# A change to a kernel

A Trainium2 kernel in raw Bass. Each change is traced through the code before it is run; then its result is given, and at the end why.

## The inputs

The reference program's inputs, by name, type and shape:

~~~text
x: float32 [128, 64, 256]
cond_2048: float32 [128, 512]
L0_cond_W_in: float32 [1024, 256]
L0_cond_W_conv: float32 [512, 1, 4]
L0_cond_b_conv: float32 [512]
L0_cond_ln_g: float32 [512]
L0_cond_ln_b: float32 [512]
L0_cond_W_xproj: float32 [48, 512]
L0_cond_W_dt: float32 [16, 16]
L0_cond_b_dt: float32 [16]
L0_cond_A_log: float32 [16]
L0_cond_D: float32 [512]
L0_cond_W_out: float32 [256, 512]
L1_cond_q_weight: float32 [256, 256]
L1_cond_k_weight: float32 [256, 256]
L1_cond_v_weight: float32 [256, 256]
L1_cond_w_weight: float32 [256, 256]
L1_cond_u_weight: float32 [256, 256]
~~~

## The kernel

This version passes the check below. Parts that the changes do not touch are left out, as marked.

~~~python
from contextlib import ExitStack
import concourse.bass as bass
from concourse import mybir
F32 = mybir.dt.float32
BF16 = mybir.dt.bfloat16
ALU = mybir.AluOpType
ACT = mybir.ActivationFunctionType
AX_X = mybir.AxisListType.X
ds = bass.ds
def mamba_attention_kernel(nc, x, cond, W_in, W_conv, b_conv, ln_g, ln_b, W_xproj, W_dt, b_dt, A_log, D,
                           W_out, q_w, k_w, v_w, w_w, u_w, out):
    B, S, DM = x.shape
    DI = W_conv.shape[0]
    DS = A_log.shape[0]
    TAPS = W_conv.shape[2]
    P = 128
    TOK = 2 * S
    PAIRS = 8
    TPP = B // 2 // PAIRS
    MC = DI // P
    KC = DM // P
# ... lines 22 to 24 left out
    STEPS = 8
    SLICES = S // STEPS
    HALF = STEPS // 2
    PARTS = 3
# ... lines 29 to 33 left out
    with ctx:
        def sb(name, shape, dt=F32):
            return ctx.enter_context(nc.sbuf_tensor(name, shape, dt))
        def pb(name, shape=(P, 512), dt=F32):
            return ctx.enter_context(nc.psum_tensor(name, list(shape), dt))
        def sem(name):
# ... lines 40 to 50 stand in the diff
        eps = sb("eps", [P, 2])
        WinT = sb("WinT", [P, KC, 2 * DI])
        WoutT = sb("WoutT", [P, MC, DM])
        WxT = sb("WxT", [P, MC, NPROJ])
        L1T = sb("L1T", [P, 5, KC, DM])
        condT = sb("condT", [P, MC, B])
# ... lines 57 to 72 stand in the diff
        st_x = stage[0:NPROJ, 5632:6144]
        st_dt = sb("st_dt", [DS, DI])
        sq_l1 = stage[:, 0:2560].rearrange("p (w k o) -> p w k o", w=5, k=KC)
        sq_cond = stage[:, 2560:3072].rearrange("p (m b) -> p m b", m=MC)
        a_x = sb("a_x", [P, DM])
        a_xT = sb("a_xT", [P, KC, TOK])
# ... lines 79 to 86 stand in the diff
        a_mv = sb("a_mv", [P, 2])
        a_ve = sb("a_ve", [P, 1])
        a_nmu = sb("a_nmu", [P, 1])
        a_nb = sb("a_nb", [P, 1])
        a_rs = sb("a_rs", [P, 1])
        a_z = sb("a_z", [P, DI])
        a_xg = sb("a_xg", [P, DI])
        a_xn = sb("a_xn", [P, DI])
        a_r1 = sb("a_r1", [P, DI])
        a_parts = sb("a_parts", [P, PARTS, DI], BF16)
# ... lines 97 to 106 stand in the diff
        rp = [sb(f"rp_{r}", [P, S]) for r in range(2)]
# ... lines 108 to 128 stand in the diff
        c_mv = sb("c_mv", [P, 2])
        c_ve = sb("c_ve", [P, 1])
        c_nmu = sb("c_nmu", [P, 1])
        c_nb = sb("c_nb", [P, 1])
        c_rs = sb("c_rs", [P, 1])
        c_z = sb("c_z", [P, DM])
        c_zT = sb("c_zT", [P, KC, TOK])
# ... lines 136 to 148 left out
        c_f2 = sb("c_f2", [P, DM])
        c_out = sb("c_out", [P, DM])
        ps_x = [[pb(f"ps_x_{r}_{h}") for h in range(2)] for r in range(2)]
        ps_y = pb("ps_y")
# ... lines 153 to 176 stand in the diff
                which, count = item.split(":")
                eng.sem_inc(s[which], int(count))
        TILES = PAIRS * TPP
        A_LEAD = TPP + 1
        C1_LAG = TPP
# ... lines 182 to 218 left out
                           L1T[:, w, :, :].rearrange("p k o -> p (k o)")))
        groups.append(([(m * P, cond_nat[:, m * P:(m + 1) * P]) for m in range(MC)],
                       condT[:, :, :].rearrange("p m b -> p (m b)")))
# ... lines 222 to 227 stand in the diff
        o_tok = out.rearrange("b t c -> (b t) c")
        @block.sync
        def _(sp):
            sp.dma_start(st_in, W_in.rearrange("(c p) i -> p c i", p=P)).then_inc(s["w_ld"], 16)
            sp.dma_start(st_out, W_out.rearrange("(c p) i -> p c i", p=P)).then_inc(s["w_ld"], 16)
            for w, src in enumerate((q_w, k_w, v_w, w_w, u_w)):
                sp.dma_start(st_l1[:, w], src.rearrange("(c p) i -> p c i", p=P)).then_inc(s["w_ld"], 16)
            sp.dma_start(cond_nat[:, :], cond).then_inc(s["w_ld"], 16)
# ... lines 236 to 243 stand in the diff
            sp.dma_start(b_row[:, :], ln_b.partition_broadcast(P)).then_inc(s["w_cst"], 16)
            for j in range(TPP):
                sp.dma_start(a_col[j * DS:(j + 1) * DS, 0:1], A_log.unsqueeze(1),
# ... lines 247 to 254 stand in the diff
            sp.dma_start(row_dram[:, 0:DM], cond_nat[:, 0:DM]).then_inc(s["w_row"], 16)
            sp.wait_ge(s["w_dpow"], 1)
            sp.dma_start(row_dram[:, DM:3 * DM], dco[:, 3:5, :].rearrange("p w o -> p (w o)")).then_inc(s["w_row"], 16)
            sp.wait_ge(s["w_row"], 32)
# ... lines 259 to 265 stand in the diff
                if A:
                    a = sl + A_LEAD
                    na = a + 1
                    sp.wait_ge(s["a_xTp"], na + 1)
                    sp.dma_start(a_x[:, :], x_tok[ds((a + 1) % TILES * TOK, TOK), :]).then_inc(s["a_ld"], 16)
                if C1:
                    c = sl - C1_LAG
                    sp.wait_ge(s["c_xTp"], c + 1)
# ... lines 274 to 281 stand in the diff
                    for r in range(2):
                        sp.dma_start(c_wu[r * S:(r + 1) * S, :, :].rearrange("p w o -> p (w o)"),
                                     row_dram[ds(c * 2 + r, 1), DM:3 * DM].to_broadcast([S, 2 * DM]))\
                            .then_inc(s["c_ld_wu"], 16)
# ... lines 286 to 296 left out
                if A:
                    sp.wait_ge(s["a_p3"], na + 1)
                    sp.wait_ge(s["a_p2"], na + 1)
                    for r in range(2):
                        for q in range(PARTS):
                            sp.dma_start(xs_dram[ds(a // TPP * SLICES, SLICES), r, ds(a % TPP + q * TPP, 1), :, :]
# ... lines 303 to 310 stand in the diff
                                     a_bcT[:, r * S:(r + 1) * S]).then_inc(s["a_st"], 16)
                if B_:
                    load_xs(sl + 2, (sl + 1) % TILES, 1)
                if C2:
# ... lines 315 to 320 stand in the diff
                sp.wait_ge(s["a_st"], stored)
                for r in range(2):
                    for k in range(3):
                        sp.dma_start(raw[r][:, k, :],
                                     bct_dram[ds(i, 1), r].rearrange("o j (k d) t -> k (o j) d t", k=3)[k])\
                            .then_inc(s["b_ld_raw"], 16)
                if isinstance(i, int) and i == 0:
                    for h in range(2):
                        load_xs(1, 0, h)
            run(sp, slice_, before_scan)
# ... lines 331 to 336 stand in the diff
        def _(pool):
# ... lines 338 to 376 stand in the diff
                pool.tensor_tensor(a_ve[:, :], a_mv[:, 1:2], eps[:, 0:1], ALU.add).then_inc(s["a_ve"], 1)
                pool.tensor_tensor(a_nmu[:, :], a_mv[:, 0:1], neg_one[:, :], ALU.mult).then_inc(s["a_nmu"], 1)
                pool.wait_ge(s["a_ve"], n + 1)
                pool.wait_ge(s["a_z"], n)
                pool.tensor_tensor(a_rs[:, :], a_ve[:, :], half_pow[:, 0:1], ALU.pow).then_inc(s["a_rs"], 1)
                pool.wait_ge(s["a_nmu"], n + 1)
                pool.wait_ge(s["a_rs"], n + 1)
                pool.tensor_tensor(a_nb[:, :], a_rs[:, :], a_nmu[:, :], ALU.mult).then_inc(s["a_nb"], 1)
            def a_affine(n):
                pool.wait_ge(s["a_z"], n + 1)
# ... lines 387 to 392 stand in the diff
            def a_split(n):
                pool.wait_ge(s["a_p1"], n + 1)
                pool.wait_ge(s["a_p2"], n)
                pool.tensor_tensor(a_r1[:, :], a_xn[:, :], a_parts[:, 0, :], ALU.subtract).then_inc(s["a_r1"], 1)
                pool.wait_ge(s["a_ss"], n + 1)
                pool.wait_ge(s["a_nm"], n)
                pool.tensor_tensor(a_nrm[:, 0:1], a_ss[:, :], half_pow[:, 1:2], ALU.pow).then_inc(s["a_nr"], 1)
                pool.wait_ge(s["a_p2"], n + 1)
                pool.wait_ge(s["a_st"], 144 * n)
# ... lines 402 to 418 stand in the diff
                pool.wait_ge(s["c_z"], n)
                pool.tensor_tensor(c_xm[:, :], c_x1[:, :], c_s1[:, :], ALU.mult).then_inc(s["c_xm"], 1)
# ... lines 421 to 437 left out
            def slice_(i, j, A, B_, C1, C2):
                sl = i * SLICES + j
                na, n1, n2 = sl + A_LEAD + 1, sl - C1_LAG + 1, sl - C2_LAG + 1
                if C2:
                    c_style(n2)
                    c_norm(n2)
                if A:
# ... lines 445 to 463 stand in the diff
                    pe.wait_ge(s["w_ev"], g - 1)
                for at, src in moves:
                    mm = pe.transpose(banks[g % 2][:, at:at + P], src, ident[:, :])
                mm.then_inc(s["w_tp"], 1)
            pe.wait_ge(s["w_cst"], W_CONSTS * 16)
# ... lines 469 to 477 left out
            for w in range(5):
# ... lines 479 to 484 left out
                else:
                    dst = (ps_x[0][1], ps_x[1][0])[w - 3]
                    for k in range(KC):
                        mm = pe.matmul(dst[:, 0:DM], sq_cond[:, KC + k, :], sq_l1[:, w, k, :],
                                       start=(k == 0), stop=(k == KC - 1))
# ... lines 490 to 497 stand in the diff
                for k in range(KC):
                    mm = pe.transpose(ps_a[:, k * TOK:(k + 1) * TOK], a_x[:, k * P:(k + 1) * P], ident[:, :])
                mm.then_inc(s["a_xTp"], 1)
            def a_project_in(n):
                pe.wait_ge(s["a_xT"], n + 1)
# ... lines 503 to 532 left out
            def a_transpose_bc(n):
                pe.wait_ge(s["a_bc"], 2 * n + 2)
                pe.transpose(ps_a[:, 0:TOK], a_bc[:, :], ident[:, :]).then_inc(s["a_bcTp"], 1)
            def spread(sl, t, r):
                h, tt = t // HALF, t % HALF
# ... lines 538 to 557 stand in the diff
                for k in range(KC):
                    mm = pe.transpose(ps_c1[:, k * TOK:(k + 1) * TOK], c_x[:, k * P:(k + 1) * P], ident[:, :])
# ... lines 560 to 574 stand in the diff
                for k in range(KC):
                    mm = pe.transpose(ps_c1[:, k * TOK:(k + 1) * TOK], c_z[:, k * P:(k + 1) * P], ident[:, :])
                mm.then_inc(s["c_zTp"], 1)
            def c_project_qv(n):
                pe.wait_ge(s["c_zT"], n + 1)
# ... lines 580 to 628 left out
            def c_project_wu(n):
# ... lines 630 to 634 left out
                mm.then_inc(s["c_fin"], 1)
            def slice_(i, j, A, B_, C1, C2):
                sl = i * SLICES + j
                na, n1, n2 = sl + A_LEAD + 1, sl - C1_LAG + 1, sl - C2_LAG + 1
                for t in range(STEPS):
# ... lines 640 to 648 stand in the diff
                    if t == 1:
                        if A:
# ... lines 651 to 674 left out
                    if t == 6:
                        if C2:
                            c_weigh_v(n2)
                        if C1:
                            c_project_gate(n1)
                        if A:
                            a_transpose_xn(na)
# ... lines 682 to 687 stand in the diff
                            c_project_out(n1)
                        if C2:
                            c_project_wu(n2)
# ... lines 691 to 698 stand in the diff
            give_head_start(act, "act")
            banks = (ps_c1, ps_c2)
            for g, (_, dst) in enumerate(groups):
                act.wait_ge(s["w_tp"], g + 1)
                act.activation(dst, banks[g % 2][:, :], ACT.Copy).then_inc(s["w_ev"], 1)
# ... lines 704 to 711 left out
            act.wait_ge(s["w_ev"], NG + 2)
            act.activation(stage[:, 0:2560], L1T[:, :, :, :].rearrange("p w k o -> p (w k o)"), ACT.Square)\
                .then_inc(s["w_sq"], 1)
            act.activation(stage[:, 2560:3072], condT[:, :, :].rearrange("p m b -> p (m b)"), ACT.Square)\
# ... lines 716 to 722 stand in the diff
                act.activation(a_xT[:, :, :].rearrange("p k t -> p (k t)"), ps_a[:, 0:KC * TOK], ACT.Copy)\
                    .then_inc(s["a_xT"], 1)
# ... lines 725 to 735 left out
            def a_first_part(n):
# ... lines 737 to 741 left out
                act.activation(a_th[:, :], a_xn[:, :], ACT.Square, accum_out=a_ss[:, :]).then_inc(s["a_ss"], 1)
            def a_second_part(n):
                act.wait_ge(s["a_r1"], n + 1)
# ... lines 745 to 751 stand in the diff
            def a_take_bcT(n):
                act.wait_ge(s["a_bcTp"], n + 1)
                act.wait_ge(s["a_st"], 144 * n)
# ... lines 755 to 767 stand in the diff
                act.activation(c_xT[:, :, :].rearrange("p k t -> p (k t)"), ps_c1[:, 0:KC * TOK], ACT.Copy)\
                    .then_inc(s["c_xT"], 1)
            def c_tanh(n):
# ... lines 771 to 776 stand in the diff
                act.activation(c_z[:, :], c_xm[:, :], ACT.Identity, bias=c_nb[:, :], scale=c_rs[:, :])\
                    .then_inc(s["c_z"], 1)
            def c_take_zT(n):
                act.wait_ge(s["c_zTp"], n + 1)
# ... lines 781 to 821 left out
            def slice_(i, j, A, B_, C1, C2):
                sl = i * SLICES + j
                na, n1, n2 = sl + A_LEAD + 1, sl - C1_LAG + 1, sl - C2_LAG + 1
# ... lines 825 to 846 left out
                if C1:
                    c_tanh(n1)
                if A:
                    a_take_xnT(na)
# ... lines 851 to 889 stand in the diff
                dve.tensor_tensor(a_xr[:, :, :, TAPS - 1:PADT],
                                  ps_a[:, :].rearrange("p (m r t) -> p m r t", m=MC, r=2),
                                  condT[:, :, ds(a * 2, 2)].unsqueeze(3).to_broadcast([P, MC, 2, S]), ALU.add)\
                    .then_inc(s["a_xr"], 1)
# ... lines 894 to 906 left out
            def a_scale_b(n):
                dve.wait_ge(s["a_nr"], n + 1)
                dve.tensor_scalar(a_nrm[:, 1:2], a_nrm[:, 0:1], 1.0, None, ALU.min).then_inc(s["a_nm"], 1)
                dve.wait_ge(s["a_proj"], n + 1)
                dve.wait_ge(s["a_nm"], n + 1)
                dve.wait_ge(s["a_bcTp"], n)
                dve.tensor_copy(a_bc[:, DS:NPROJ], ps_a[:, DS:NPROJ]).then_inc(s["a_bc"], 1)
# ... lines 914 to 920 stand in the diff
                dve.wait_ge(s["b_prep"], 14 * (i + 1) + 2)
                for r in range(2):
                    dve.tensor_tensor_scan(pr[r][:, :], ad[r][:, :], zeros[:, :], 1.0, ALU.mult, ALU.add)\
                        .then_inc(s["b_prep"], 1)
# ... lines 925 to 939 stand in the diff
                for r in range(2):
                    dve.wait_ge(s["b_spread"], 2 * step + r + 1)
                    dve.wait_ge(s["b_g"], 2 * step + r - 1 if t else 2 * step)
                    dve.scalar_tensor_tensor(gu[r][:, :], ps_x[r][t % 2][:, :],
                                             bd[r][:, ds(at, 1)], gc[r][:, (t - 1) % RING, :],
                                             ALU.mult, ALU.add).then_inc(s["b_u"], 1)
            def scan_clip(sl, at, t):
# ... lines 947 to 955 stand in the diff
                dve.scalar_tensor_tensor(c_sg[:, :], c_th[:, :], 1.0, ps_c1[:, :], ALU.add, ALU.mult)\
# ... lines 957 to 966 stand in the diff
                dve.scalar_tensor_tensor(c_x1[:, :], ps_c1[:, 0:DM], 0.5, c_x[:, :], ALU.mult, ALU.add)\
                    .then_inc(s["c_x1"], 1)
            def c_stats(n):
                dve.wait_ge(s["c_xm"], n + 1)
# ... lines 971 to 974 left out
                dve.sem_inc(s["c_seen"], 1)
# ... lines 976 to 1001 left out
            def c_demodulate(n):
# ... lines 1003 to 1005 left out
                dve.tensor_tensor(c_f[:, :, :].rearrange("p w o -> p (w o)"), ps_c2[:, :],
                                  c_wu[:, :, :].rearrange("p w o -> p (w o)"), ALU.mult).then_inc(s["c_f"], 1)
            def slice_(i, j, A, B_, C1, C2):
                sl = i * SLICES + j
                a, c2 = sl + A_LEAD, sl - C2_LAG
# ... lines 1011 to 1017 stand in the diff
                    if t == 0 and C2:
                        c_residual(n2)
                    if t == 1 and C2:
# ... lines 1021 to 1026 stand in the diff
                    if t == 2:
                        if C2:
                            c_scale_qv(c2, n2)
# ... lines 1030 to 1072 left out
~~~

## The check

Each version is built for the chip and then run in the instruction-level simulator with its race detector on. The run must end, and the outputs must be finite and agree with the reference within bounds. A version can fail by a data race, a semaphore race, a deadlock, NaN or inf, wrong values, a read of memory that it has not written, or a refusal by the build. The simulator fills memory that was never written with NaN and refuses most reads of bytes that still belong to an earlier tile.

## Change 1, to the kernel above

~~~diff
--- before.py
+++ after.py
@@ -40,11 +40,11 @@
             return ctx.enter_context(nc.semaphore(name))
         xs_dram = nc.dram_tensor("xn_parts", [PAIRS * SLICES, 2, PARTS * TPP, STEPS, DI], BF16).ap()
         bct_dram = nc.dram_tensor("b_c_dt", [PAIRS, 2, TPP, NPROJ, S], F32).ap()
-        dx_dram = nc.dram_tensor("skip_d_xn", [PAIRS * TPP, P, MC * TOK], F32).ap()
+        dx_dram = nc.dram_tensor("skip_d_xn", [PAIRS * TPP, TOK, DI], F32).ap()
+        y_dram = nc.dram_tensor("scan_out", [PAIRS, TPP, 2, S, DI], F32).ap()
         row_dram = nc.dram_tensor("style_rows", [B, 3 * DM], F32).ap()
         ident = sb("ident", [P, P])
-        sel = sb("sel", [PARTS * TPP, P], BF16)
-        band = sb("band", [PARTS * TPP, 3, P])
+        sel = sb("sel", [P, P], BF16)
         mask = sb("mask", [P, HPC])
         neg_one = sb("neg_one", [P, 1])
         half_pow = sb("half_pow", [P, 2])
@@ -57,16 +57,17 @@
         qk_scale = sb("qk_scale", [P, KC, B])
         v_scale = sb("v_scale", [P, KC, B])
         conv_w = sb("conv_w", [P, MC, TAPS])
-        d_col = sb("d_col", [P, MC])
+        d_row = sb("d_row", [P, DI])
         g_row = sb("g_row", [P, DI])
         b_row = sb("b_row", [P, DI])
         a_col = sb("a_col", [P, 2])
         bdt_col = sb("bdt_col", [NPROJ, 1])
         wdtT = sb("wdtT", [DS, DS])
-        yT = sb("yT", [P, MC, 2 * TPP, 2, S])
-        stage = yT[:, :, :, :, :].rearrange("p m u r t -> p (m u r t)")
+        stage = sb("stage", [P, 7936])
         dco = stage[:, 6144:7424].rearrange("p (w o) -> p w o", w=5)
         cond_nat = stage[:, 7424:7936]
+        dm_x = stage[:, 3072:4352]
+        dm_t = stage[:, 4352:5632]
         st_in = stage[:, 0:2048].rearrange("p (c i) -> p c i", c=8)
         st_out = stage[:, 2048:3072].rearrange("p (c i) -> p c i", c=2)
         st_l1 = stage[:, 3072:5632].rearrange("p (w c i) -> p w c i", w=5, c=2)
@@ -79,8 +80,8 @@
         PADT = S + TAPS - 1
         a_xr = sb("a_xr", [P, MC, 2, PADT])
         conv_diag = sb("conv_diag", [P, MC, TAPS, P])
-        bias_in = sb("bias_in", [P, DI])
-        ones = sb("ones", [P, P])
+        bias_in = sb("bias_in", [P, DI], BF16)
+        ones = sb("ones", [P, P], BF16)
         a_th = sb("a_th", [P, MC * TOK])
         a_xc = sb("a_xc", [P, MC, TOK])
         a_bn = sb("a_bn", [P, 6])
@@ -97,10 +98,10 @@
         a_ss = sb("a_ss", [P, 1])
         a_nrm = sb("a_nrm", [P, 2])
         a_xnT = sb("a_xnT", [P, MC, TOK])
-        a_dx = sb("a_dx", [P, MC, TOK])
+        a_dx = sb("a_dx", [P, DI])
         a_bc = sb("a_bc", [P, P])
         a_bcT = sb("a_bcT", [NPROJ, TOK])
-        xs_sb = [[sb(f"xs_{r}_{h}", [PARTS * TPP, HALF, DI], BF16) for h in range(2)] for r in range(2)]
+        xs_sb = sb("xs_sb", [P, HALF, DI], BF16)
         raw = [sb(f"raw_{r}", [P, 3, S]) for r in range(2)]
         ad = [sb(f"ad_{r}", [P, S]) for r in range(2)]
         pr = [sb(f"pr_{r}", [P, S]) for r in range(2)]
@@ -108,21 +109,26 @@
         hi = [sb(f"hi_{r}", [P, S]) for r in range(2)]
         lo = [sb(f"lo_{r}", [P, S]) for r in range(2)]
         bd = [sb(f"bd_{r}", [P, S]) for r in range(2)]
-        cp = [sb(f"cp_{r}", [P, S]) for r in range(2)]
-        cm = [sb(f"cm_{r}", [P, S, TPP]) for r in range(2)]
+        cp = sb("cp", [P, 2, S])
+        UNITS = STEPS // 2
+        cms = sb("cms", [P, 2, 2, UNITS * 40])
         RING = 4
         gu = [sb(f"gu_{r}", [P, DI]) for r in range(2)]
         gc = [sb(f"gc_{r}", [P, RING, DI]) for r in range(2)]
         zeros = sb("zeros", [P, S])
+        y_sb = sb("y_sb", [P, DI])
+        band = gc[0][:, :, :].rearrange("p k (a m) -> p (k a) m", m=P)
         c_x = sb("c_x", [P, DM])
-        c_dx = sb("c_dx", [P, MC, TOK])
+        c_dx = sb("c_dx", [P, DI])
+        c_y = sb("c_y", [P, DI])
         c_s1 = sb("c_s1", [P, DM])
         c_wu = sb("c_wu", [P, 2, DM])
         c_xT = sb("c_xT", [P, KC, TOK])
-        c_th = sb("c_th", [P, MC * TOK])
-        c_sg = sb("c_sg", [P, MC * TOK])
-        c_yd = sb("c_yd", [P, MC, TOK])
-        c_yg = sb("c_yg", [P, MC, TOK])
+        c_th = sb("c_th", [P, DI])
+        c_sg = sb("c_sg", [P, DI])
+        c_yd = sb("c_yd", [P, DI])
+        c_yg = sb("c_yg", [P, DI])
+        c_ygT = sb("c_ygT", [P, MC, TOK])
         c_x1 = sb("c_x1", [P, DM])
         c_xm = sb("c_xm", [P, DM])
         c_bn = sb("c_bn", [P, 6])
@@ -153,24 +159,24 @@
         ps_a = pb("ps_a")
         ps_c1 = pb("ps_c1")
         ps_c2 = pb("ps_c2")
-        names = """w_ld w_cst w_tp w_ev w_sq w_dp w_de w_dpow w_scale w_row w_a w_pool w_bc w_diag
+        names = """w_ld w_cst w_tp w_ev w_sq w_dp w_de w_dpow w_scale w_row w_a w_pool w_bc w_diag w_bias w_dm
             a_ld a_st a_xTp a_xT a_inp a_xr a_conv a_th a_xc a_xcT a_st1 a_seen a_mv a_nmu a_ve a_rs a_nb
             a_z a_xg a_xn a_p1 a_r1 a_p2 a_p3 a_ss a_nr a_nm a_xnTp a_xnT a_dx a_proj a_bc a_bcTp a_bcT
-            b_ld_raw b_prep b_cm b_ld_xs0 b_ld_xs1 b_spread b_u b_g b_read b_yev
-            c_ld_x c_ld_dx c_ld_s1 c_ld_wu c_xTp c_xT c_gate c_th c_sg c_yd c_yg c_wout c_x1 c_xm c_st1 c_seen
+            b_ld_raw b_prep b_cm b_ld_xs0 b_ld_xs1 b_spread b_u b_g b_read b_yev b_cms b_yst
+            c_ld_x c_ld_dx c_ld_s1 c_ld_wu c_xTp c_xT c_gate c_th c_sg c_yd c_yg c_ygTp c_ygT c_ld_y c_wout c_x1 c_xm c_st1 c_seen
             c_mv c_nmu c_ve c_rs c_nb c_z c_zTp c_zT c_qv c_q c_vs c_k c_kbd c_vd c_vTp c_vbd c_sc
             c_mx c_sub c_e c_pTp c_pT c_pv c_rc c_o c_oTp c_oT c_fin c_f c_f2 c_out c_st""".split()
         s = {n: sem(n) for n in names}
         head_start = {
-            "dve": """a_xr:1 a_xc:1 a_st1:1 a_mv:1 a_nm:1 a_bc:2 b_prep:14 b_cm:4 b_u:16 b_g:16 c_sg:1 c_yg:1
+            "dve": """a_xr:1 a_xc:1 a_st1:1 a_mv:1 a_nm:1 a_bc:2 b_prep:14 b_cm:2 b_cms:2 b_u:20 b_g:16 c_sg:1 c_yg:1
                 c_x1:1 c_st1:1 c_mv:1 c_q:1 c_vs:1 c_mx:2 c_sub:2 c_rc:1 c_o:1 c_f:1""",
             "pe": """a_xTp:1 a_inp:1 a_conv:1 a_xcT:1 a_xnTp:1 a_proj:1 a_bcTp:1 b_spread:16 b_read:16 c_xTp:1
-                c_gate:1 c_wout:1 c_zTp:1 c_qv:1 c_k:1 c_vTp:1 c_sc:2 c_pTp:2 c_pv:1 c_oTp:1 c_fin:1""",
-            "act": """a_xT:1 a_th:1 a_z:1 a_p1:1 a_ss:1 a_p2:1 a_xnT:1 a_bcT:2 b_yev:2 c_xT:1 c_th:1 c_z:1 c_zT:1
+                c_gate:1 c_ygTp:1 c_wout:1 c_zTp:1 c_qv:1 c_k:1 c_vTp:1 c_sc:2 c_pTp:2 c_pv:1 c_oTp:1 c_fin:1""",
+            "act": """a_xT:1 a_th:1 a_z:1 a_p1:1 a_ss:1 a_p2:1 a_xnT:1 a_bcT:2 b_yev:1 c_xT:1 c_th:1 c_ygT:1 c_z:1 c_zT:1
                 c_kbd:1 c_vd:1 c_vbd:1 c_e:2 c_pT:2 c_oT:1""",
             "pool": """a_nmu:1 a_ve:1 a_rs:1 a_nb:1 a_xg:1 a_xn:1 a_r1:1 a_p3:1 a_nr:1 a_dx:1 c_yd:1 c_xm:1
                 c_nmu:1 c_ve:1 c_rs:1 c_nb:1 c_f2:1 c_out:1""",
-            "sp": "a_ld:16 a_st:144 b_ld_raw:96 b_ld_xs0:32 b_ld_xs1:32 c_ld_x:16 c_ld_dx:16 c_ld_s1:32 c_ld_wu:32 c_st:16",
+            "sp": "a_ld:16 a_st:144 b_ld_raw:96 b_ld_xs0:32 b_ld_xs1:32 b_yst:64 c_ld_x:16 c_ld_dx:16 c_ld_y:16 c_ld_s1:32 c_ld_wu:32 c_st:16",
         }
         def give_head_start(eng, name):
             for item in head_start[name].split():
@@ -222,6 +228,7 @@
         NG = len(groups)
         W_LOADS = 5 + 3
         W_CONSTS = 8 + TPP
+        W_POOL = 12
         def bcast_mid(ap, n):
             return ap.unsqueeze(2).to_broadcast([ap.shape[0], ap.shape[1], n])
         x_tok = x.rearrange("b t c -> (b t) c")
@@ -236,8 +243,7 @@
             sp.dma_start(st_x, W_xproj).then_inc(s["w_cst"], 16)
             sp.dma_start(st_dt[:, :], W_xproj[2 * DS:3 * DS, :]).then_inc(s["w_cst"], 16)
             sp.dma_start(wdtT[:, :], W_dt.rearrange("a b -> b a"), allow_slow_non_contiguous=True).then_inc(s["w_cst"], 16)
-            sp.dma_start(d_col[:, :], D.rearrange("(m p) -> p m", p=P),
-                         allow_slow_non_contiguous=True).then_inc(s["w_cst"], 16)
+            sp.dma_start(d_row[:, :], D.partition_broadcast(P)).then_inc(s["w_cst"], 16)
             sp.dma_start(conv_w[:, :, :], W_conv.rearrange("(m p) o k -> p m (o k)", p=P),
                          allow_slow_non_contiguous=True).then_inc(s["w_cst"], 16)
             sp.dma_start(g_row[:, :], ln_g.partition_broadcast(P)).then_inc(s["w_cst"], 16)
@@ -247,8 +253,7 @@
                              allow_slow_non_contiguous=True).then_inc(s["w_cst"], 16)
             sp.dma_start(bdt_col[2 * DS:3 * DS, :], b_dt.unsqueeze(1),
                          allow_slow_non_contiguous=True).then_inc(s["w_cst"], 16)
-            sp.wait_ge(s["w_diag"], 1)
-            sp.dma_start(bias_in[0:1, :], b_conv.unsqueeze(0)).then_inc(s["w_bc"], 16)
+            sp.dma_start(a_xg[:, :], b_conv.partition_broadcast(P)).then_inc(s["w_bc"], 16)
             give_head_start(sp, "sp")
             sp.dma_start(a_x[:, :], x_tok[0:TOK, :]).then_inc(s["a_ld"], 16)
             sp.wait_ge(s["w_ld"], 16 * W_LOADS)
@@ -259,7 +264,9 @@
             def load_xs(sl, at, h):
                 sp.wait_ge(s["b_spread"], 2 * STEPS * sl - (1 - h) * STEPS)
                 for r in range(2):
-                    sp.dma_start(xs_sb[r][h][:, :, :], xs_dram[ds(at, 1), r, :, h * HALF:(h + 1) * HALF, :]
+                    quad = 32 * (2 * h + r)
+                    sp.dma_start(xs_sb[quad:quad + PARTS * TPP, :, :],
+                                 xs_dram[ds(at, 1), r, :, h * HALF:(h + 1) * HALF, :]
                                  .rearrange("o q t c -> (o q) t c")).then_inc(s[f"b_ld_xs{h}"], 16)
             def slice_(i, j, A, B_, C1, C2):
                 sl = i * SLICES + j
@@ -274,8 +281,11 @@
                     sp.wait_ge(s["c_x1"], c + 1)
                     sp.dma_start(c_x[:, :], x_tok[ds(c * TOK, TOK), :]).then_inc(s["c_ld_x"], 16)
                     sp.wait_ge(s["c_yd"], c + 1)
-                    sp.dma_start(c_dx[:, :, :].rearrange("p m t -> p (m t)"),
-                                 dx_dram[ds(c, 1)].rearrange("u p c -> (u p) c")).then_inc(s["c_ld_dx"], 16)
+                    sp.dma_start(c_dx[:, :], dx_dram[ds(c, 1)].rearrange("u p c -> (u p) c"))\
+                        .then_inc(s["c_ld_dx"], 16)
+                    sp.wait_ge(s["b_yst"], 64 * (SLICES * i + 1))
+                    sp.dma_start(c_y[:, :], y_dram[ds(i - 1, 1), ds(j, 1)].rearrange("i j r t c -> (i j r t) c"))\
+                        .then_inc(s["c_ld_y"], 16)
                 if C2:
                     c = sl - C2_LAG
                     sp.wait_ge(s["c_f"], c + 1)
@@ -303,8 +313,7 @@
                                          .rearrange("l o t c -> l (o t) c"),
                                          a_parts[r * S:(r + 1) * S, q, :]).then_inc(s["a_st"], 16)
                     sp.wait_ge(s["a_dx"], na + 1)
-                    sp.dma_start(dx_dram[ds(a, 1)].rearrange("u p c -> (u p) c"),
-                                 a_dx[:, :, :].rearrange("p m t -> p (m t)")).then_inc(s["a_st"], 16)
+                    sp.dma_start(dx_dram[ds(a, 1)].rearrange("u p c -> (u p) c"), a_dx[:, :]).then_inc(s["a_st"], 16)
                     sp.wait_ge(s["a_bcT"], 2 * na + 2)
                     for r in range(2):
                         sp.dma_start(bct_dram[ds(a // TPP, 1), r, ds(a % TPP, 1)].rearrange("o u k t -> (o u k) t"),
@@ -315,6 +324,14 @@
                     c = sl - C2_LAG
                     sp.wait_ge(s["c_out"], c + 2)
                     sp.dma_start(o_tok[ds(c * TOK, TOK), :], c_out[:, :]).then_inc(s["c_st"], 16)
+                if B_:
+                    sp.wait_ge(s["b_yev"], sl + 2)
+                    for v in range(2):
+                        for r in range(2):
+                            quad = 32 * (2 * v + r)
+                            sp.dma_start(y_dram[ds(i, 1), :, r, ds(j * STEPS + v, UNITS, 2), :]
+                                         .rearrange("i b u c -> u (i b) c"),
+                                         y_sb[quad:quad + 32, :]).then_inc(s["b_yst"], 16)
             def before_scan(i):
                 used, stored = sp.snap(14 * (i + 1)), sp.snap(144 * (TPP * (i + 1) + 1))
                 sp.wait_ge(s["b_prep"], used)
@@ -331,6 +348,7 @@
             sp.wait_ge(s["c_st"], 16 * (TILES + 1))
             sp.wait_ge(s["a_st"], 144 * (TILES + 1))
             sp.wait_ge(s["a_ld"], 16 * (TILES + 2))
+            sp.wait_ge(s["b_yst"], 64 * (TILES + 1))
             sp.wait_ge(s["b_ld_xs0"], 32 * (TILES + 2))
             sp.wait_ge(s["b_ld_xs1"], 32 * (TILES + 2))
         @block.gpsimd
@@ -338,39 +356,26 @@
             give_head_start(pool, "pool")
             pool.memset(ident[:, :], 0.0).then_inc(s["w_pool"], 1)
             pool.memset(mask[:, :], 1.0).then_inc(s["w_pool"], 1)
-            pool.memset(band[:, :, :], 1.0).then_inc(s["w_pool"], 1)
+            pool.memset(band, 1.0).then_inc(s["w_pool"], 1)
             pool.memset(half_pow[:, 0:1], -0.5).then_inc(s["w_pool"], 1)
             pool.memset(half_pow[:, 1:2], 0.5).then_inc(s["w_pool"], 1)
             pool.memset(eps[:, 0:1], 4e-5)
             pool.memset(eps[:, 1:2], 1e-5)
             pool.memset(neg_one[:, :], -1.0)
-            pool.memset(ones[:, :], 1.0)
-            pool.memset(bias_in[:, :], 0.0).then_inc(s["w_diag"], 1)
+            pool.memset(bias_in[:, :], 0.0).then_inc(s["w_bc"], 1)
             pool.memset(a_bc[:, :], 0.0).then_inc(s["w_bc"], 1)
             pool.wait_ge(s["w_pool"], 5)
             pool.affine_select(out=ident[:, :], in_=ident[:, :], compare_op=ALU.not_equal, fill=1.0, base=0,
                                pattern=[[-1, P]], channel_multiplier=1).then_inc(s["w_pool"], 1)
             pool.affine_select(out=mask[:, :], in_=mask[:, :], compare_op=ALU.is_ge, fill=0.0, base=0,
                                pattern=[[-HD, HPC]], channel_multiplier=1).then_inc(s["w_pool"], 1)
-            for q in range(PARTS):
-                pool.affine_select(out=band[:, q, :], in_=band[:, q, :], compare_op=ALU.is_ge, fill=0.0,
-                                   base=DS * TPP * q, pattern=[[1, P]], channel_multiplier=-DS).then_inc(s["w_pool"], 1)
-            pool.wait_ge(s["w_pool"], 10)
+            pool.affine_select(out=band, in_=band, compare_op=ALU.is_ge, fill=0.0, base=0,
+                               pattern=[[DS * TPP, P // TPP], [1, P]], channel_multiplier=-DS).then_inc(s["w_pool"], 1)
+            pool.wait_ge(s["w_pool"], 8)
             pool.affine_select(out=mask[:, :], in_=mask[:, :], compare_op=ALU.is_ge, fill=0.0, base=HD - 1,
                                pattern=[[HD, HPC]], channel_multiplier=-1).then_inc(s["w_pool"], 1)
-            for q in range(PARTS):
-                pool.affine_select(out=band[:, q, :], in_=band[:, q, :], compare_op=ALU.is_ge, fill=0.0,
-                                   base=DS - 1 - DS * TPP * q, pattern=[[-1, P]],
-                                   channel_multiplier=DS).then_inc(s["w_pool"], 1)
-            pool.wait_ge(s["w_pool"], 14)
-            pool.tensor_tensor(band[:, 0, :], band[:, 0, :], band[:, 1, :], ALU.add).then_inc(s["w_pool"], 1)
-            pool.wait_ge(s["w_pool"], 15)
-            pool.tensor_tensor(sel[:, :], band[:, 0, :], band[:, 2, :], ALU.add).then_inc(s["w_pool"], 1)
-            def demodulate():
-                pool.wait_ge(s["w_de"], 5)
-                pool.tensor_tensor(dco[:, :, :].rearrange("p w o -> p (w o)"),
-                                   dco[:, :, :].rearrange("p w o -> p (w o)"),
-                                   half_pow[:, 0:1].to_broadcast([P, 5 * DM]), ALU.pow).then_inc(s["w_dpow"], 1)
+            pool.affine_select(out=band, in_=band, compare_op=ALU.is_ge, fill=0.0, base=DS - 1,
+                               pattern=[[-DS * TPP, P // TPP], [-1, P]], channel_multiplier=DS).then_inc(s["w_pool"], 1)
             def a_norm(n):
                 pool.wait_ge(s["a_mv"], n + 1)
                 pool.wait_ge(s["a_nb"], n)
@@ -387,6 +392,7 @@
                 pool.tensor_tensor(a_xg[:, :], a_z[:, :], g_row[:, :], ALU.mult).then_inc(s["a_xg"], 1)
                 pool.wait_ge(s["a_xg"], n + 1)
                 pool.wait_ge(s["a_xnTp"], n)
+                pool.wait_ge(s["a_dx"], n)
                 pool.wait_ge(s["a_ss"], n)
                 pool.wait_ge(s["a_p1"], n)
                 pool.tensor_tensor(a_xn[:, :], a_xg[:, :], b_row[:, :], ALU.add).then_inc(s["a_xn"], 1)
@@ -402,17 +408,13 @@
                 pool.wait_ge(s["a_r1"], n + 1)
                 pool.tensor_tensor(a_parts[:, 2, :], a_r1[:, :], a_parts[:, 1, :], ALU.subtract).then_inc(s["a_p3"], 1)
             def a_skip(n):
-                pool.wait_ge(s["a_xnT"], n + 1)
                 pool.wait_ge(s["a_st"], 144 * n)
-                pool.tensor_tensor(a_dx[:, :, :], a_xnT[:, :, :], bcast_mid(d_col[:, :], TOK), ALU.mult)\
-                    .then_inc(s["a_dx"], 1)
-            def c_sum_skip(i, c, n):
+                pool.tensor_tensor(a_dx[:, :], a_xn[:, :], d_row[:, :], ALU.mult).then_inc(s["a_dx"], 1)
+            def c_sum_skip(n):
                 pool.wait_ge(s["c_ld_dx"], 16 * (n + 1))
-                pool.wait_ge(s["b_yev"], 2 * SLICES * i + 2)
+                pool.wait_ge(s["c_ld_y"], 16 * (n + 1))
                 pool.wait_ge(s["c_yg"], n)
-                pool.tensor_tensor(c_yd[:, :, :], c_dx[:, :, :],
-                                   yT[:, :, ds(c % (2 * TPP), 1)].rearrange("p m u r t -> p m (u r t)"), ALU.add)\
-                    .then_inc(s["c_yd"], 1)
+                pool.tensor_tensor(c_yd[:, :], c_dx[:, :], c_y[:, :], ALU.add).then_inc(s["c_yd"], 1)
             def c_style(n):
                 pool.wait_ge(s["c_x1"], n + 1)
                 pool.wait_ge(s["c_ld_s1"], 32 * (n + 1))
@@ -445,19 +447,18 @@
                     a_norm(na)
                     a_affine(na)
                 if C1:
-                    c_sum_skip(i, sl - C1_LAG, n1)
+                    c_sum_skip(n1)
                 if A:
                     a_split(na)
                     a_skip(na)
                 if C2:
                     c_final(n2)
-            demodulate()
             run(pool, slice_)
         @block.tensor
         def _(pe):
             give_head_start(pe, "pe")
             banks = (ps_c1, ps_c2)
-            pe.wait_ge(s["w_pool"], 16)
+            pe.wait_ge(s["w_pool"], W_POOL)
             pe.wait_ge(s["w_ld"], 16 * W_LOADS)
             for g, (moves, _) in enumerate(groups):
                 if g >= 2:
@@ -490,8 +491,8 @@
                 mm.then_inc(s["w_dp"], 1)
             pe.wait_ge(s["w_de"], 5)
             pe.wait_ge(s["w_ev"], NG + 2)
-            pe.wait_ge(s["w_diag"], 2)
-            pe.wait_ge(s["w_bc"], 17)
+            pe.wait_ge(s["w_diag"], 1)
+            pe.wait_ge(s["w_bias"], 6)
             def a_transpose_x(n):
                 pe.wait_ge(s["a_ld"], 16 * (n + 1))
                 pe.wait_ge(s["a_bcT"], 2 * n)
@@ -538,20 +539,20 @@
                 if tt == 0:
                     pe.wait_ge(s[f"b_ld_xs{h}"], 32 * (sl + 1))
                 pe.wait_ge(s["b_u"], (sl * STEPS + t) * 2 + r + 1)
-                pe.matmul(ps_x[r][t % 2][:, :], sel[:, :], xs_sb[r][h][:, tt, :], start=True, stop=True)\
-                    .then_inc(s["b_spread"], 1)
-            def read_out(i, j, t, r):
-                step = (i * SLICES + j + 1) * STEPS + t
-                pe.wait_ge(s["b_g"], step * 2 + r + 1)
-                if t == 0 and r == 0:
-                    pe.wait_ge(s["b_cm"], 4 * (i + 2))
-                    pe.wait_ge(s["b_yev"], 2 * (i * SLICES + j + 1))
-                for m in range(MC):
-                    at = ((m * 2 + r) * STEPS + t) * TPP
-                    mm = pe.matmul(ps_y[:, at:at + TPP], gc[r][:, t % RING, m * P:(m + 1) * P],
-                                   cm[r][:, ds(j * STEPS + t, 1), :].rearrange("p u b -> p (u b)"),
-                                   start=True, stop=True)
-                mm.then_inc(s["b_read"], 1)
+                quad = 32 * (2 * h + r)
+                pe.matmul(ps_x[r][t % 2][:, :], sel[quad:quad + PARTS * TPP, :], xs_sb[quad:quad + PARTS * TPP, tt, :],
+                          start=True, stop=True).then_inc(s["b_spread"], 1)
+            def read_out(sl, u):
+                if u == 0:
+                    pe.wait_ge(s["b_cms"], 2 * sl + 2)
+                    pe.wait_ge(s["b_yev"], sl)
+                pe.wait_ge(s["b_g"], (sl * STEPS + 2 * u + 2) * 2)
+                for v in range(2):
+                    for r in range(2):
+                        quad = 32 * (2 * v + r)
+                        pe.matmul(ps_y[quad:quad + 32, :], cms[:, v, r, 32 * u:32 * (u + 1)],
+                                  gc[r][:, (2 * u + v) % RING, :], start=(u == 0), stop=(u == UNITS - 1))\
+                            .then_inc(s["b_read"], 1)
             def c_transpose_x(n):
                 pe.wait_ge(s["c_ld_x"], 16 * (n + 1))
                 pe.wait_ge(s["c_pT"], 2 * n)
@@ -560,15 +561,18 @@
                 mm.then_inc(s["c_xTp"], 1)
             def c_project_gate(n):
                 pe.wait_ge(s["c_xT"], n + 1)
-                for m in range(MC):
-                    for k in range(KC):
-                        mm = pe.matmul(ps_c1[:, m * TOK:(m + 1) * TOK], WinT[:, k, DI + m * P:DI + (m + 1) * P],
-                                       c_xT[:, k, :], start=(k == 0), stop=(k == KC - 1))
+                for k in range(KC):
+                    mm = pe.matmul(ps_c1[:, :], c_xT[:, k, :], WinT[:, k, DI:2 * DI], start=(k == 0), stop=(k == KC - 1))
                 mm.then_inc(s["c_gate"], 1)
-            def c_project_out(n):
+            def c_transpose_yg(n):
                 pe.wait_ge(s["c_yg"], n + 1)
                 for m in range(MC):
-                    mm = pe.matmul(ps_c1[:, 0:DM], c_yg[:, m, :], WoutT[:, m, :], start=(m == 0), stop=(m == MC - 1))
+                    mm = pe.transpose(ps_c1[:, m * TOK:(m + 1) * TOK], c_yg[:, m * P:(m + 1) * P], ident[:, :])
+                mm.then_inc(s["c_ygTp"], 1)
+            def c_project_out(n):
+                pe.wait_ge(s["c_ygT"], n + 1)
+                for m in range(MC):
+                    mm = pe.matmul(ps_c1[:, 0:DM], c_ygT[:, m, :], WoutT[:, m, :], start=(m == 0), stop=(m == MC - 1))
                 mm.then_inc(s["c_wout"], 1)
             def c_transpose_z(n):
                 pe.wait_ge(s["c_z"], n + 1)
@@ -640,9 +644,8 @@
                     if B_:
                         spread(sl + 1, t, 0)
                         spread(sl + 1, t, 1)
-                        if t >= 1:
-                            read_out(i, j, t - 1, 0)
-                            read_out(i, j, t - 1, 1)
+                        if t in (2, 4, 6):
+                            read_out(sl + 1, t // 2 - 1)
                     if t == 0:
                         if A:
                             a_transpose_x(na)
@@ -682,6 +685,8 @@
                     if t == 7:
                         if C2:
                             c_transpose_o(n2)
+                        if C1:
+                            c_transpose_yg(n1)
                         if A:
                             a_project_bc(na)
                         if C1:
@@ -691,8 +696,7 @@
                         if A:
                             a_transpose_bc(na)
                 if B_:
-                    read_out(i, j, STEPS - 1, 0)
-                    read_out(i, j, STEPS - 1, 1)
+                    read_out(sl + 1, UNITS - 1)
             run(pe, slice_)
         @block.scalar
         def _(act):
@@ -716,7 +720,9 @@
                 .then_inc(s["w_sq"], 1)
             for w, src in enumerate((ps_a, ps_y, ps_x[0][0], ps_x[0][1], ps_x[1][0])):
                 act.wait_ge(s["w_dp"], w + 1)
-                act.activation(dco[:, w, :], src[:, 0:DM], ACT.Copy, bias=1e-8).then_inc(s["w_de"], 1)
+                act.activation(dm_x[:, w * DM:(w + 1) * DM], src[:, 0:DM], ACT.Copy, bias=1e-8).then_inc(s["w_de"], 1)
+            act.wait_ge(s["w_de"], 5)
+            act.activation(dco[:, :, :].rearrange("p w o -> p (w o)"), dm_x, ACT.Sqrt).then_inc(s["w_de"], 1)
             def a_take_xT(n):
                 act.wait_ge(s["a_xTp"], n + 1)
                 act.wait_ge(s["a_inp"], n)
@@ -745,7 +751,6 @@
                 act.activation(a_parts[:, 1, :], a_r1[:, :], ACT.Copy).then_inc(s["a_p2"], 1)
             def a_take_xnT(n):
                 act.wait_ge(s["a_xnTp"], n + 1)
-                act.wait_ge(s["a_dx"], n)
                 act.wait_ge(s["a_proj"], n)
                 act.activation(a_xnT[:, :, :].rearrange("p m t -> p (m t)"), ps_a[:, :], ACT.Copy)\
                     .then_inc(s["a_xnT"], 1)
@@ -755,13 +760,10 @@
                 act.activation(a_bcT[0:2 * DS, :], ps_a[0:2 * DS, 0:TOK], ACT.Copy).then_inc(s["a_bcT"], 1)
                 act.activation(a_bcT[2 * DS:NPROJ, :], ps_a[2 * DS:NPROJ, 0:TOK], ACT.Tanh,
                                bias=bdt_col[2 * DS:NPROJ, :]).then_inc(s["a_bcT"], 1)
-            def b_take_y(i, j):
-                act.wait_ge(s["b_read"], 2 * STEPS * (i * SLICES + j + 2) + 2 * RING)
-                for r in range(2):
-                    act.activation(yT[:, :, ds(i % 2 * TPP, TPP), r, ds(j * STEPS, STEPS)]
-                                   .rearrange("p m b t -> p m t b"),
-                                   ps_y[:, :].rearrange("p (m r t b) -> p m r t b", m=MC, r=2, t=STEPS)[:, :, r],
-                                   ACT.Copy).then_inc(s["b_yev"], 1)
+            def b_take_y(sl):
+                act.wait_ge(s["b_read"], 2 * STEPS * (sl + 1))
+                act.wait_ge(s["b_yst"], 64 * sl)
+                act.activation(y_sb[:, :], ps_y[:, :], ACT.Copy).then_inc(s["b_yev"], 1)
             def c_take_xT(n):
                 act.wait_ge(s["c_xTp"], n + 1)
                 act.wait_ge(s["c_gate"], n)
@@ -771,6 +773,11 @@
                 act.wait_ge(s["c_gate"], n + 1)
                 act.wait_ge(s["c_sg"], n)
                 act.activation(c_th[:, :], ps_c1[:, :], ACT.Tanh, scale=0.5).then_inc(s["c_th"], 1)
+            def c_take_ygT(n):
+                act.wait_ge(s["c_ygTp"], n + 1)
+                act.wait_ge(s["c_wout"], n)
+                act.activation(c_ygT[:, :, :].rearrange("p m t -> p (m t)"), ps_c1[:, :], ACT.Copy)\
+                    .then_inc(s["c_ygT"], 1)
             def c_normalise(n):
                 act.wait_ge(s["c_nb"], n + 1)
                 act.wait_ge(s["c_zTp"], n)
@@ -851,39 +858,67 @@
                     a_second_part(na)
                 if C2:
                     c_take_oT(n2)
+                if C1:
+                    c_take_ygT(n1)
                 if A:
                     a_take_bcT(na)
                 if B_:
-                    b_take_y(i, j)
+                    b_take_y(sl + 1)
             run(act, slice_)
         @block.vector
         def _(dve):
             dve.memset(a_xr[:, :, :, :], 0.0).then_inc(s["w_scale"], 1)
             dve.memset(c_vbd[:, :, :, :, :], 0.0).then_inc(s["w_scale"], 1)
-            dve.memset(gu[0][:, 0:1], 0.0).then_inc(s["b_read"], 2 * RING)
-            dve.memset(gu[1][:, 0:1], 0.0).then_inc(s["b_u"], 4)
             dve.memset(zeros[:, :], 0.0).then_inc(s["w_scale"], 1)
+            dve.memset(cms[:, :, :, :], 0.0).then_inc(s["w_scale"], 1)
+            dve.memset(ones[:, :], 1.0).then_inc(s["w_scale"], 1)
             give_head_start(dve, "dve")
-            dve.wait_ge(s["w_scale"], 3)
+            dve.wait_ge(s["w_scale"], 5)
             for a in range(2):
                 dve.memset(c_vbd[a * S:(a + 1) * S, :, :, a, HD:VW], 1.0).then_inc(s["w_scale"], 1)
             dve.wait_ge(s["w_cst"], W_CONSTS * 16)
-            dve.wait_ge(s["w_pool"], 16)
+            dve.wait_ge(s["w_pool"], W_POOL - 2)
+            dve.tensor_reduce(gc[1][:, 0, 0:P], band.rearrange("p g m -> p m g"), AX_X, ALU.add).then_inc(s["w_pool"], 1)
+            dve.wait_ge(s["w_pool"], W_POOL - 1)
+            dve.tensor_copy(sel[:, :], gc[1][:, 0, 0:P]).then_inc(s["w_pool"], 1)
             for m in range(MC):
                 for tap in range(TAPS):
                     ins = dve.tensor_scalar(conv_diag[:, m, tap, :], ident[:, :], conv_w[:, m, tap:tap + 1], None,
                                             ALU.mult)
             ins.then_inc(s["w_diag"], 1)
+            dve.wait_ge(s["w_bc"], 18)
+            dve.tensor_copy(a_parts[:, 0, :], a_xg[:, :]).then_inc(s["w_bias"], 1)
+            dve.wait_ge(s["w_bias"], 1)
+            dve.tensor_tensor(a_r1[:, :], a_xg[:, :], a_parts[:, 0, :], ALU.subtract).then_inc(s["w_bias"], 1)
+            dve.wait_ge(s["w_bias"], 2)
+            dve.tensor_copy(a_parts[:, 1, :], a_r1[:, :]).then_inc(s["w_bias"], 1)
+            dve.wait_ge(s["w_bias"], 3)
+            dve.tensor_copy(bias_in[0:1, :], a_parts[0:1, 0, :]).then_inc(s["w_bias"], 1)
+            dve.tensor_copy(bias_in[32:33, :], a_parts[32:33, 1, :]).then_inc(s["w_bias"], 1)
+            dve.tensor_tensor(bias_in[64:65, :], a_r1[64:65, :], a_parts[64:65, 1, :], ALU.subtract)\
+                .then_inc(s["w_bias"], 1)
             dve.wait_ge(s["w_a"], 1)
             dve.tensor_scalar(a_col[:, 1:2], a_col[:, 1:2], -0.01, None, ALU.mult).then_inc(s["w_scale"], 1)
-            dve.wait_ge(s["w_dpow"], 1)
+            rsq = dco[:, :, :].rearrange("p w o -> p (w o)")
+            dve.wait_ge(s["w_de"], 6)
+            dve.reciprocal(rsq, rsq).then_inc(s["w_dm"], 1)
+            for step in range(2):
+                dve.wait_ge(s["w_dm"], 4 * step + 1)
+                dve.tensor_tensor(dm_t, rsq, rsq, ALU.mult).then_inc(s["w_dm"], 1)
+                dve.wait_ge(s["w_dm"], 4 * step + 2)
+                dve.tensor_tensor(dm_t, dm_t, dm_x, ALU.mult).then_inc(s["w_dm"], 1)
+                dve.wait_ge(s["w_dm"], 4 * step + 3)
+                dve.tensor_scalar(dm_t, dm_t, -0.5, 1.5, ALU.mult, ALU.add).then_inc(s["w_dm"], 1)
+                dve.wait_ge(s["w_dm"], 4 * step + 4)
+                dve.tensor_tensor(rsq, rsq, dm_t, ALU.mult).then_inc(s["w_dm"], 1)
+            dve.wait_ge(s["w_dm"], 9)
+            dve.sem_inc(s["w_dpow"], 1)
             dve.scalar_tensor_tensor(qk_scale[:, :, :].rearrange("p c b -> p (c b)"), dco[:, 0, :], HD ** -0.5,
                                      dco[:, 1, :], ALU.mult, ALU.mult).then_inc(s["w_scale"], 1)
             dve.tensor_tensor(v_scale[:, :, :].rearrange("p c b -> p (c b)"), dco[:, 2, :],
                               condT[:, KC:2 * KC, :].rearrange("p c b -> p (c b)"), ALU.mult)\
                 .then_inc(s["w_scale"], 1)
-            dve.wait_ge(s["w_scale"], 8)
-            dve.wait_ge(s["w_bc"], 17)
+            dve.wait_ge(s["w_scale"], 10)
             def a_add_style(a, n):
                 dve.wait_ge(s["a_inp"], n + 1)
                 dve.wait_ge(s["a_conv"], n)
@@ -914,7 +949,7 @@
                 dve.tensor_scalar(a_bc[:, 0:DS], ps_a[:, 0:DS], a_nrm[:, 1:2], None, ALU.mult).then_inc(s["a_bc"], 1)
             def prep_b(i):
                 dve.wait_ge(s["b_ld_raw"], 96 * (i + 2))
-                dve.wait_ge(s["b_read"], 2 * S * i + 2 * STEPS + 2 * RING)
+                dve.wait_ge(s["b_read"], 2 * S * i + 2 * STEPS)
                 for r in range(2):
                     dve.tensor_scalar(ad[r][:, :], raw[r][:, 2, :], a_col[:, 1:2], 1.0, ALU.mult, ALU.add)\
                         .then_inc(s["b_prep"], 1)
@@ -925,15 +960,12 @@
                 dve.wait_ge(s["b_prep"], 14 * (i + 1) + 4)
                 for r in range(2):
                     dve.reciprocal(rp[r][:, :], pr[r][:, :]).then_inc(s["b_prep"], 1)
-                    dve.tensor_tensor(cp[r][:, :], raw[r][:, 1, :], pr[r][:, :], ALU.mult).then_inc(s["b_prep"], 1)
+                    dve.tensor_tensor(cp[:, r, :], raw[r][:, 1, :], pr[r][:, :], ALU.mult).then_inc(s["b_prep"], 1)
                 dve.wait_ge(s["b_prep"], 14 * (i + 1) + 8)
                 for r in range(2):
                     dve.tensor_scalar(hi[r][:, :], rp[r][:, :], CLIP, None, ALU.mult).then_inc(s["b_prep"], 1)
                     dve.tensor_scalar(lo[r][:, :], rp[r][:, :], -CLIP, None, ALU.mult).then_inc(s["b_prep"], 1)
                     dve.tensor_tensor(bd[r][:, :], raw[r][:, 0, :], rp[r][:, :], ALU.mult).then_inc(s["b_prep"], 1)
-                    dve.tensor_tensor(cm[r][:, :, :], bcast_mid(cp[r][:, :], TPP),
-                                      mask[:, :].unsqueeze(1).to_broadcast([P, S, TPP]), ALU.mult)\
-                        .then_inc(s["b_cm"], 1)
                     dve.memset(gc[r][:, RING - 1, :], 0.0).then_inc(s["b_cm"], 1)
             def scan_add(sl, at, t):
                 step = sl * STEPS + t
@@ -947,9 +979,18 @@
                 step = sl * STEPS + t
                 for r in range(2):
                     dve.wait_ge(s["b_u"], 2 * step + r + 1 + 4)
-                    dve.wait_ge(s["b_read"], 2 * step + r + 1)
+                    dve.wait_ge(s["b_read"], 2 * STEPS * sl + 4 * (t // 2) - 4)
                     dve.tensor_scalar(gc[r][:, t % RING, :], gu[r][:, :], hi[r][:, ds(at, 1)],
                                       lo[r][:, ds(at, 1)], ALU.min, ALU.max).then_inc(s["b_g"], 1)
+            def spread_c(i, j):
+                sl = i * SLICES + j + 1
+                dve.wait_ge(s["b_read"], 2 * STEPS * sl)
+                for v in range(2):
+                    dve.tensor_tensor(
+                        cms[:, v].rearrange("p r (u c) -> p r u c", c=40)[:, :, :, 0:TPP],
+                        cp[:, :, ds(j * STEPS + v, UNITS, 2)].unsqueeze(3).to_broadcast([P, 2, UNITS, TPP]),
+                        mask[:, :].unsqueeze(1).unsqueeze(1).to_broadcast([P, 2, UNITS, TPP]), ALU.mult)\
+                        .then_inc(s["b_cms"], 1)
             def c_gate_y(n):
                 dve.wait_ge(s["c_th"], n + 1)
                 dve.wait_ge(s["c_yg"], n)
@@ -957,10 +998,8 @@
                     .then_inc(s["c_sg"], 1)
                 dve.wait_ge(s["c_sg"], n + 1)
                 dve.wait_ge(s["c_yd"], n + 1)
-                dve.wait_ge(s["c_wout"], n)
-                dve.tensor_tensor(c_yg[:, :, :].rearrange("p m t -> p (m t)"),
-                                  c_yd[:, :, :].rearrange("p m t -> p (m t)"), c_sg[:, :], ALU.mult)\
-                    .then_inc(s["c_yg"], 1)
+                dve.wait_ge(s["c_ygTp"], n)
+                dve.tensor_tensor(c_yg[:, :], c_yd[:, :], c_sg[:, :], ALU.mult).then_inc(s["c_yg"], 1)
             def c_residual(n):
                 dve.wait_ge(s["c_wout"], n + 1)
                 dve.wait_ge(s["c_out"], n)
@@ -1011,7 +1050,7 @@
                 na, n1, n2 = a + 1, sl - C1_LAG + 1, c2 + 1
                 if B_:
                     dve.wait_ge(s["b_prep"], 14 * (i + 1) + 14)
-                    dve.wait_ge(s["b_cm"], 4 * (i + 2))
+                    dve.wait_ge(s["b_cm"], 2 * (i + 2))
                 for t in range(STEPS):
                     if B_:
                         scan_add(sl + 1, j * STEPS + t, t)
@@ -1021,6 +1060,8 @@
                         c_stats(n2)
                     if B_:
                         scan_clip(sl + 1, j * STEPS + t, t)
+                    if t == 0 and B_:
+                        spread_c(i, j)
                     if t == 1:
                         if A:
                             a_add_style(a, na)
~~~

### Trace

1. Hunks in order.
- DRAM: dx_dram becomes [64,TOK,DI]; y_dram is new.
- SBUF: band moves into gc[0]; sel becomes [P,P]; d_col becomes d_row; stage stands alone (7936), with dm_x and dm_t; bias_in and ones are BF16; xs_sb is one tile in quadrants; cm becomes cms; y_sb, c_y and c_ygT are added.
- Semaphores: w_bias, w_dm, b_cms, b_yst, c_ygTp, c_ygT, c_ld_y, with new head starts.
- SP: b_conv goes into a_xg; xs loads go by quadrant; c_y is loaded; y is stored.
- Pool: band selects, a_skip from a_xn, c_sum_skip; demodulate is removed.
- PE: W_POOL waits, quadrant spread, read_out by units, token-major gate, c_transpose_yg.
- ACT: dm_x and Sqrt, b_take_y into y_sb, c_take_ygT.
- DVE: sel, bias parts, Newton steps, spread_c, new clip wait.

2. Sizes. The patterns give DS*TPP = 128, with TPP = 8, DS = 16, S = 64, SLICES = 8, DI = 512, DM = 256. Per partition, xs_sb drops from 16384 to 4096 B; cm 4096 becomes cms 2560; stage loses 1024. The additions d_row, y_sb, c_y and c_ygT are about 2 KiB each. Net space shrinks.

3. w_pool. Five memsets give 5, three selects 8, two more 10. DVE waits `W_POOL - 2` = 10, reduces (11), waits 11, copies (12). PE waits 12. Band keeps 0 <= 128g + m - 16p <= 15, so the sum over g gives 1 where m//16 == p%8. That holds from each quadrant start, since 32 is a multiple of 8. The reduce result goes to gc[1], which no other engine touches yet.

4. Bias. w_bc: bias_in 1, a_bc 1, DMA 16, and DVE waits 18. w_bias goes 1, 2, 3, then three writes make 6, and PE waits 6. Rows 0, 32 and 64 hold three bf16 parts; the memset zeroes the others. ones is written by DVE before w_diag, which PE awaits. Could Pool overwrite a_xg, or ACT a_parts, while DVE still reads them? The first a_norm has n = 1 and waits a_mv >= 2; head start gives 1, so a real DVE increment, issued after this setup, is needed. The bias matmul itself is left out, so its operand slice cannot be checked; both operands changed dtype together.

5. Demodulation. ACT makes w_de 5, waits 5, and writes Sqrt into dco (6). DVE waits 6. w_dm: reciprocal 1, then 2 to 5, then 6 to 9, each step waiting for its predecessor; w_dpow follows the wait for 9. The formula y*(1.5 - 0.5*x*y*y) is the reciprocal root. dm_x and dm_t cover 3072:5632, the former st_l1; ACT writes there only after w_dp, behind PE's transposes. sq_l1, sq_cond and dco do not overlap them. w_scale: 5 memsets, 7, 8, 10; the wait is 10.

6. Spread. sel and xs_sb both start at 32*(2h+r) with 24 rows. The Trainium skill's TensorE page allows start partitions 0/32/64/96. Do different row tiles meet in one PSUM bank? ps_x[r][1] takes t=3 (h=0) and t=5 (h=1), but t=5 waits b_u from the scan_add that has read t=3. No concurrent pair remains.

7. cms layout. Unit u is written at 40u..40u+7 and PE reads 32u..32u+31, so the nonzero columns are local 8u..8u+7. For u=3: 120..127 within 96..127, local 24..31. Output row quad+8u+b matches the store's `u (i b) c`. All other columns are zero from the memset. The instruction has three free dimensions, as a_add_style does with [P,MC,2,S].

8. ps_y groups. Four quadrants of one bank each use start at u=0. The skill's PSUM page says the bits are cleared per bank and quadrant, so one group does not clear another. Four units of 32 partitions fill all 128 rows before ACT reads.

9. Ring counts. Before outer slice sl, b_read is 16+16sl, which is 16*slp with slp = sl+1. The clip at t waits 16slp+4*(t//2)-4. At t=0 it needs previous unit 2, the reader of step 4 in slot 0. At t=2 it needs previous unit 3. At t=4 it needs current unit 0; at t=7, unit 1. Each matches the slot's reader. spread_c waits 16slp, so all earlier cms reads are finished. prep_b waits 128i+16, the end of the prior pair, before touching cp and slot 3.

10. Is there a cycle? PE issues unit 0 after spread t=2 and needs b_g for steps 0 and 1. The old code waited for step 1 in the same place, and steps 3 and 5 at t=4 and t=6 likewise. Clip 6 needs PE's t=4 read, which precedes the spread 6 that scan_add 6 already requires. spread_c needs the last unit of the previous slice, which is ahead of the spread feeding this slice's scan_add 0. No backward edge appears.

11. y path. b_yev: head 1, then sl+2 after slice sl; SP waits sl+2 and PE unit 0 waits sl+1. ACT waits b_read 16(sl+2) and b_yst 64(sl+1), reached by the head start plus sl stores. The next store needs this ACT's increment, so it cannot fill the count. The c_y load waits 64*(8i+1): at j=0 exactly every issued store, so the DMAs sharing this semaphore must all have landed. At i=1 that is 576 = 64+512. Later j keep that order. Rows of y_dram[i-1,j] are (r t), the token layout of c_dx. c_y is reused only after c_yd c+1.

12. b_cm: head 2, then 2(i+2). b_cms: head 2, needed 2sl+4. b_u: head 20 replaces 16+4. b_read: head 16, the removed extra 8 also gone from prep_b and ACT.

13. Skip. a_dx reads a_xn after a_p1 n+1, so a_xn is complete. The store of the previous a_dx is held by 144n. The next a_xn write waits the added a_dx n. The dropped a_dx wait in a_take_xnT guarded a read that no longer exists. d_row is one of the W_CONSTS loads.

14. Gate. ps_c1 receives [TOK,DI], 512 columns, one bank. Could c_transpose_yg overwrite the gate early? It waits c_yg n+1, issued after c_sg n+1, itself behind c_th n+1, so both readers are done. c_project_out waits c_ygT n+1 before rewriting the bank. c_yg is reused after c_ygTp n, c_ygT after c_wout n. ACT takes oT, ygT, bcT in PE's order of production. The bank of c_transpose_o is left out; the old full-bank gate was live at the same place.

15. Weighing. No printed line gives a fault. The riskiest new access is the reuse of gc slots under paired reads, closed by `dve.wait_ge(s["b_read"], 2 * STEPS * sl + 4 * (t // 2) - 4)`. Next is ps_y shared by four quadrant groups, closed by the b_yev wait at u=0. What remains open is the unseen bias matmul and the build's acceptance of quadrant 96. The forecast is that the version should pass.

Verdict before the run: it passes the check (chance of passing: 82 in 100).

### Result

The version passed the check.

## Why change 1 passed

A near version failed with a data race:

~~~text
RaceCondition: Single-core race (core 0)
WRITE(ones) without proper synchronization with prior op WRITE(ones) which is DVE instruction #5, but this WRITE is only synchronized with DVE instructions through #0.
Prior Instruction I-4820 : DVE Memset out=[dt.bfloat16@ones_set:[[128, 128], [1, 128]]] mode=Const constant=16256  update:S[w_scale]++1
Current Instruction I-1454 :  PL Memset out=[dt.bfloat16@ones_set:[[128, 128], [1, 128]]] mode=Const constant=16256 
~~~

From that version to this one:

~~~diff
--- before.py
+++ after.py
@@ -363,6 +363,6 @@
             pool.memset(eps[:, 1:2], 1e-5)
             pool.memset(neg_one[:, :], -1.0)
-            pool.memset(ones[:, :], 1.0)
             pool.memset(bias_in[:, :], 0.0).then_inc(s["w_bc"], 1)
+            pool.memset(a_bc[:, :], 0.0).then_inc(s["w_bc"], 1)
             pool.wait_ge(s["w_pool"], 5)
             pool.affine_select(out=ident[:, :], in_=ident[:, :], compare_op=ALU.not_equal, fill=1.0, base=0,
@@ -492,5 +492,5 @@
             pe.wait_ge(s["w_de"], 5)
             pe.wait_ge(s["w_ev"], NG + 2)
-            pe.wait_ge(s["w_diag"], 2)
+            pe.wait_ge(s["w_diag"], 1)
             pe.wait_ge(s["w_bias"], 6)
             def a_transpose_x(n):
@@ -887,5 +887,5 @@
                                             ALU.mult)
             ins.then_inc(s["w_diag"], 1)
-            dve.wait_ge(s["w_bc"], 17)
+            dve.wait_ge(s["w_bc"], 18)
             dve.tensor_copy(a_parts[:, 0, :], a_xg[:, :]).then_inc(s["w_bias"], 1)
             dve.wait_ge(s["w_bias"], 1)
~~~

The place that could most easily break is the change of writer for `ones`. The kernel before the change filled it on Pool with `pool.memset(ones[:, :], 1.0)`. The change adds `dve.memset(ones[:, :], 1.0).then_inc(s["w_scale"], 1)`, so the Pool line must go or be ordered with it, and in this version it is gone.

The near version kept both. Its message names exactly that pair: I-4820, a DVE Memset of `ones` that updates `w_scale`, and I-1454, a Pool Memset of `ones` with no update. Pool had no wait reaching DVE instruction #5 and was synchronized only through #0. The rule comes from the message: two writes of the same bytes on different engines need an ordering, and it is reported even though both write constant 16256.

The repair also restores the Pool memset of `a_bc`, raises DVE's `w_bc` wait from 17 to 18, and lowers PE's `w_diag` wait from 2 to 1, which matches the single printed increment of `w_diag`; the message does not concern these lines. In the version that passed, DVE waits `dve.wait_ge(s["w_scale"], 5)`, which counts all five opening memsets, before it later increments `w_diag`. PE waits `pe.wait_ge(s["w_diag"], 1)` before its main work. The other filled operand, `bias_in`, also changes hands, but its Pool memset increments `w_bc`, and DVE waits for 18 (1 + 1 + 16) before writing its rows.

The trace in hindsight. The forecast was right. Step 4 holds the deciding fact in one clause, "ones is written by DVE before w_diag, which PE awaits". No step lists the removed Pool memset, so the double-writer risk was closed only implicitly, and step 15 ranked the gc slots and ps_y first.

Step 8 is false in "Four units of 32 partitions fill all 128 rows": the four (v, r) quadrants fill the rows, and the four units accumulate in each of them.

The recounted sums in steps 3, 5, 7, 9, 11 and 12 hold. Step 4 left the bias matmul open and step 14 relied on left-out lines for the bank of `c_transpose_o`. The pass settles both for the simulator, along with the build's acceptance of quadrant 96. Chip behaviour: not run.

To carry over. When a change moves the initialising write of a buffer to another engine, check that the old engine's write is gone or ordered by a semaphore, even if both write the same constant.
